# Layer normalisation, full attention, stacked local windowed attention layers and gated mix

A Trainium2 kernel in raw Bass, and a series of changes to it. Each change is traced through the code, then its result is given.

The kernel keeps activations as 128 feature rows by 8 blocks of 512 tokens in SBUF and runs normalisation, attention, local-stack and gated-mix passes over them. In `attention_pass` each engine runs the same `program` of units, in which one block is projected and split, another has its row maxima taken, and a third is scored, exponentiated and multiplied by its values. Queries and keys are split into three bf16 parts, stored to a DRAM scratch and reloaded as stacked rows for the score products. `local_stack` works in four chunks of four heads per block, with the chunks of one block overlapping those of the block before. Within a pass the engines are ordered by semaphores: a `Tally` counts what an engine has waited for, and `settle` subtracts those counts so that the next unit starts from low values.

## The inputs

The reference program's inputs, by name, type and shape:

~~~text
L0_attn_x: float32 [8, 512, 128]
L0_attn_Wq: float32 [128, 128]
L0_attn_bq: float32 [128]
L0_attn_Wk: float32 [128, 128]
L0_attn_bk: float32 [128]
L0_attn_Wv: float32 [128, 128]
L0_attn_bv: float32 [128]
L0_attn_Wo: float32 [128, 128]
L0_attn_bo: float32 [128]
L0_ffn_Wqkv: float32 [6, 128, 3072]
L0_ffn_q_scale: float32 [6, 64]
L0_ffn_k_scale: float32 [6, 64]
L0_ffn_Wo: float32 [6, 1024, 128]
L0_ffn_ln_g: float32 [6, 128]
L0_ffn_ln_b: float32 [6, 128]
L0_ffn_W1: float32 [6, 128, 682]
L0_ffn_b1: float32 [6, 682]
L0_ffn_W2: float32 [6, 341, 128]
L0_ffn_b2: float32 [6, 128]
L1_attn_Wq: float32 [128, 128]
L1_attn_bq: float32 [128]
L1_attn_Wk: float32 [128, 128]
L1_attn_bk: float32 [128]
L1_attn_Wv: float32 [128, 128]
L1_attn_bv: float32 [128]
L1_attn_Wp: float32 [128, 128]
L1_attn_bp: float32 [128]
L1_ffn_W_r: float32 [128, 128]
L1_ffn_W_k: float32 [128, 128]
L1_ffn_W_v: float32 [128, 128]
L1_ffn_mu_r: float32 [128]
L1_ffn_mu_k: float32 [128]
~~~

## The kernel

This version passes the check below. Parts that the changes do not touch are left out, as marked.

~~~python
import math
from contextlib import ExitStack, contextmanager
import numpy as np
import concourse.bass as bass
from concourse import mybir
F32 = mybir.dt.float32
BF16 = mybir.dt.bfloat16
I32 = mybir.dt.int32
ALU = mybir.AluOpType
ACT = mybir.ActivationFunctionType
AX = mybir.AxisListType
D = 128
NB = 8
T = 512
NT = T // 128
LN_EPS = 1e-5
H = 16
HD = D // H
SPLIT = 3
KROWS = SPLIT * SPLIT * HD
ROWS = KROWS + SPLIT
VW = 32
DEPTH = 6
DH = 64
HALF = DH // 2
INNER = H * DH
WIN = 32
NC = 4
CH = H // NC
KC = T + WIN
DI = int(D * 4 * 2 / 3)
FCH = [128, 128, DI - 256]
MASKED = -1e37
QK_SCALE = 8.0
NVEC = 13
RSQRT_MAGIC = float(0x5F3759DF)
class Tally:
    def __init__(self):
        self.used = {}
    def next(self, sem, n=1):
        count = self.used.get(sem.name, (sem, 0))[1] + n
        self.used[sem.name] = (sem, count)
        return count
    def settle(self, eng):
        for sem, count in self.used.values():
            if count:
                eng.sem_inc(sem, -count)
        self.used = {}
@contextmanager
def semaphore_set(nc, prefix):
    with ExitStack() as ctx:
        taken = []
        def sem(name):
            taken.append(ctx.enter_context(nc.semaphore(f"{prefix}_{name}")))
            return taken[-1]
        yield sem
        with nc.Block() as block:
            @block.sync
            def _(sp):
                for s in taken:
                    sp.sem_clear(s)
# ... lines 62 to 75 left out
def layernorm_pass(nc, name, C, src, dst_parts):
    with ExitStack() as ctx:
        def sb(n, shape, dt=F32):
            return ctx.enter_context(nc.sbuf_tensor(f"{name}_{n}", shape, dt))
# ... lines 80 to 85 left out
        mean_ps = [ctx.enter_context(nc.psum_tensor(f"{name}_mean{i}", [D, T], F32)) for i in range(2)]
        var_ps = ctx.enter_context(nc.psum_tensor(f"{name}_varp", [D, NB * NT], F32))
        bc_ps = [ctx.enter_context(nc.psum_tensor(f"{name}_bc{i}", [D, T], F32)) for i in range(2)]
# ... lines 89 to 92 left out
        def _(pe):
            def mean(b):
                if b >= 2:
                    pe.wait_ge(centred, b - 1)
                nc.tensor.matmul(mean_ps[b % 2][:], C["inv"][:], src[:, b, :], start=True, stop=True).then_inc(mean_ready, 1)
            mean(0)
            for b in range(NB):
# ... lines 100 to 115 left out
        def _(act):
            for b in range(NB):
                act.wait_ge(centred, b + 1)
                if b >= 2:
                    act.wait_ge(var_ready, b - 1)
                nc.scalar.activation(sq[:, b % 2, :], xc[:, b, :], ACT.Square).then_inc(squared, 1)
        @block.vector
        def _(v):
            tally = Tally()
            for b in range(NB):
                v.wait_ge(mean_ready, b + 1)
                nc.vector.tensor_tensor(xc[:, b, :], src[:, b, :], mean_ps[b % 2][:], ALU.subtract).then_inc(centred, 1)
            v.wait_ge(var_ready, NB)
            nc.vector.tensor_scalar(var[:], var_ps[:], LN_EPS, None, ALU.add).then_inc(step, 1)
# ... lines 130 to 136 left out
def attention_pass(nc, name, C, x, xn, w, rope):
    wq_d, bqkv_d, wk_d, wv_d, bv_d, wo_d, bo_d = w
    with ExitStack() as ctx:
        def sb(n, shape, dt=F32):
            return ctx.enter_context(nc.sbuf_tensor(f"{name}_{n}", shape, dt))
# ... lines 142 to 150 left out
        qk = sb("qk", [D, 2, T])
        parts = sb("parts", [D, SPLIT, 2, T], BF16)
        left = sb("left", [D, 2, T])
        qs = [sb(f"qs{i}", [ROWS, H, T], BF16) for i in range(2)]
        ks = [sb(f"ks{i}", [ROWS, H, T], BF16) for i in range(2)]
# ... lines 156 to 158 left out
        rleft = sb("rleft", [H // 2, T])
        rparts = sb("rparts", [H // 2, SPLIT, T], BF16)
        pt = [sb(f"pt{i}", [D, 4, T]) for i in range(2)]
        oe = sb("oe", [D, T])
# ... lines 163 to 165 left out
        scratch = [nc.dram_tensor(f"{name}_scr{i}", [2, SPLIT, D, T], BF16).ap() for i in range(2)]
        rscratch = [nc.dram_tensor(f"{name}_rscr{i}", [SPLIT, H // 2, T], BF16).ap() for i in range(2)]
        pair = [ctx.enter_context(nc.psum_tensor(f"{name}_pair{i}", [D, 2, T], F32)) for i in range(2)]
        st = [ctx.enter_context(nc.psum_tensor(f"{name}_st{i}", [D, T], F32)) for i in range(2)]
        op = [ctx.enter_context(nc.psum_tensor(f"{name}_o{i}", [D, T], F32)) for i in range(2)]
# ... lines 171 to 174 left out
        v_ready = sem("vps")
        pair_act = sem("pair_act")
        pair_dve = [sem("pair_dve0"), sem("pair_dve1")]
        qk_ready = sem("qkready")
        turned = sem("turned")
        sin_ready = sem("sinr")
        rotated = sem("rotated")
        qk_split = sem("qksplit")
        pool_step, dve_step = sem("pstep"), sem("dstep")
        rest_ready = sem("rest")
        scratch_full = sem("scrf")
        qs_used = [sem("qsused0"), sem("qsused1")]
        qs_full = [sem("qsf0"), sem("qsf1")]
        s_ready = sem("sready")
        rows_ps = sem("rowsps")
        rows_ready = sem("rowsr")
        rows_split = sem("rowss")
        rscratch_full = sem("rscrf")
        rows_full = [sem("rowsf0"), sem("rowsf1")]
# ... lines 194 to 205 left out
        SC = HD ** -0.5
        def program(eng, unit):
            unit(1, 0, None, None, None)
            unit(0, 1, 0, None, None)
            unit(1, 2, 1, 0, None)
            with eng.Fori(0, NB // 2 - 2) as i:
                unit(0, 2 * i + 3, 2 * i + 2, 2 * i + 1, 2 * i)
                unit(1, 2 * i + 4, 2 * i + 3, 2 * i + 2, 2 * i + 1)
            unit(0, NB - 1, NB - 2, NB - 3, NB - 4)
            unit(1, None, NB - 1, NB - 2, NB - 3)
            unit(0, None, None, NB - 1, NB - 2)
            unit(1, None, None, None, NB - 1)
        @block.sync
        def _(sp):
            for dst, src in ((wq, wq_d), (wk, wk_d), (wv, wv_d), (wo, wo_d)):
                sp.dma_start(dst[:], src).then_inc(loaded_pe, 16)
            sp.dma_start(bqk[:], bqkv_d).then_inc(loaded_act, 16)
            if rope is not None:
                sp.dma_start(turn[:], rope[2]).then_inc(loaded_pe, 16)
                sp.dma_start(sin[:], rope[1]).then_inc(loaded_dve, 16)
                sp.dma_start(cos[:], rope[0]).then_inc(loaded_pool, 16)
            sp.dma_start(bo[:], bo_d).then_inc(loaded_dve, 16)
            sp.dma_start(bv[:], bv_d.partition_broadcast(D)).then_inc(loaded_dve, 16)
            sp.wait_ge(ones_ready, 2)
            def unit(par, s, m, e, f):
                seen = Tally()
                def load_heads(half, p):
                    h = slice(8 * half, 8 * half + 8)
                    for i in range(SPLIT):
                        r = i * SPLIT * HD
                        sp.dma_start(ks[p][r:r + SPLIT * HD, h, :],
                                     scratch[p][1].rearrange("j (e h) t -> (j e) h t", e=HD)[:, h, :]).then_inc(qs_full[half], 16)
                        for j in range(SPLIT):
                            r = (i * SPLIT + j) * HD
                            sp.dma_start(qs[p][r:r + HD, h, :],
                                         scratch[p][0, i].rearrange("(e h) t -> e h t", e=HD)[:, h, :]).then_inc(qs_full[half], 16)
                def load_rows(half, p):
                    sp.wait_ge(rows_split, seen.next(rows_split))
                    sp.dma_start(rscratch[half].rearrange("s h t -> h s t"), rparts[:]).then_inc(rscratch_full, 16)
                    sp.wait_ge(rscratch_full, seen.next(rscratch_full, 16))
                    sp.sem_inc(rparts_free, 1)
                    sp.dma_start(qs[p][KROWS:ROWS, 8 * half:8 * half + 8, :], rscratch[half]).then_inc(rows_full[half], 16)
# ... lines 248 to 253 left out
                if s is not None:
                    sp.wait_ge(qk_split, seen.next(qk_split))
                    for i in range(SPLIT):
                        sp.dma_start(scratch[1 - par][:, i].rearrange("a d t -> d a t"), parts[:, i]).then_inc(scratch_full, 16)
                    sp.wait_ge(scratch_full, seen.next(scratch_full, SPLIT * 16))
                    if e is not None:
                        sp.wait_ge(qs_used[0], seen.next(qs_used[0]))
# ... lines 261 to 265 left out
        @block.gpsimd
        def _(pool):
            for i in range(2):
                nc.gpsimd.memset(ks[1 - i][64:ROWS], 1.0).then_inc(pool_step, 1)
            pool.wait_ge(pool_step, 2)
            pool.sem_inc(pool_step, -2)
            pool.sem_inc(ones_ready, 2)
            if rope is not None:
                pool.wait_ge(loaded_pool, 16)
            def unit(par, s, m, e, f):
                seen = Tally()
                def split_rows(wait):
                    pool.wait_ge(rows_ready, seen.next(rows_ready))
                    if wait:
                        pool.wait_ge(rparts_free, seen.next(rparts_free))
                    for i in range(SPLIT):
                        last = nc.gpsimd.tensor_copy(rparts[:, i, :], rows[:] if i == 0 else rleft[:])
                        if i < SPLIT - 1:
                            last.then_inc(pool_step, 1)
                            pool.wait_ge(pool_step, seen.next(pool_step))
                            nc.gpsimd.tensor_tensor(rleft[:], rows[:] if i == 0 else rleft[:], rparts[:, i, :],
                                                    ALU.subtract).then_inc(pool_step, 1)
                            pool.wait_ge(pool_step, seen.next(pool_step))
                    last.then_inc(rows_split, 1)
                    pool.drain().then_inc(rows_used, 1)
                if e is not None:
                    split_rows(True)
                if rope is not None and s is not None:
                    pool.wait_ge(qk_ready, seen.next(qk_ready))
                    pool.wait_ge(sin_ready, seen.next(sin_ready))
                    for a in range(2):
                        nc.gpsimd.tensor_tensor(qk[:, a, :], qk[:, a, :], cos[:], ALU.mult).then_inc(pool_step, 1)
                    for a in range(2):
                        pool.wait_ge(pool_step, seen.next(pool_step))
                        last = nc.gpsimd.tensor_tensor(qk[:, a, :], qk[:, a, :], rs[:, a, :], ALU.add)
                    last.then_inc(rotated, 1)
                if m is not None:
                    split_rows(e is not None)
                seen.settle(pool)
            program(pool, unit)
        @block.scalar
        def _(act):
            act.wait_ge(loaded_act, 16)
            def unit(par, s, m, e, f):
                seen = Tally()
                before = 0 if f is None else 2
                def exponentials(n, r):
                    act.wait_ge(st_ready, seen.next(st_ready))
                    if r == 0 and n - 1 + before > 0:
                        act.wait_ge(pv_done, n - 1 + before)
                    nc.scalar.activation(pt[n % 2][:, r, :], st[r % 2][:], ACT.Exp, scale=SC).then_inc(exp_done, 1)
                def output_copy(count, g):
                    act.wait_ge(pv_done, count)
                    nc.scalar.activation(oe[:], op[g % 2][:], ACT.Copy).then_inc(oe_ready, 1)
                def rows_copy(wait):
                    act.wait_ge(rows_ps, seen.next(rows_ps))
                    if wait:
                        act.wait_ge(rows_used, seen.next(rows_used))
                    nc.scalar.activation(rows[:], pair[0][0:H // 2, 0, :], ACT.Copy).then_inc(rows_ready, 1)
                    act.drain().then_inc(pair_act, 1)
                for n in range(H):
                    if e is not None:
                        for r in range(3):
                            exponentials(n, r)
                    if n == 1 and e is not None:
                        rows_copy(True)
                    if n == 1 and m is not None:
                        nc.scalar.activation(xs[:], xn[:, m, :], ACT.Copy).then_inc(xs_ready, 1)
                    if n == 2 and f is not None:
                        act.wait_ge(of_ps, seen.next(of_ps))
                        nc.scalar.activation(of[:], pair[0][:, 0, :], ACT.Copy).then_inc(of_ready, 1)
                    if n == 4 and s is not None:
                        act.wait_ge(proj_ready, seen.next(proj_ready))
                        nc.scalar.activation(qk[:, 0, :], pair[0][:, 0, :], ACT.Identity, bias=bqk[:, 0:1])
                        nc.scalar.activation(qk[:, 1, :], pair[0][:, 1, :], ACT.Identity, bias=bqk[:, 1:2]).then_inc(qk_ready, 1)
                        act.drain().then_inc(pair_act, 1)
                    if n == 9 and m is not None:
# ... lines 343 to 347 left out
                    if f is not None and n == 0:
                        output_copy(2, 3)
                seen.next(pv_done, before + (H - 2 if e is not None else 0))
                seen.settle(act)
            program(act, unit)
        @block.vector
        def _(v):
            for i in range(2):
                nc.vector.memset(vt[i][:], 0.0).then_inc(dve_step, 1)
            v.wait_ge(dve_step, 2)
            for i in range(2):
                nc.vector.memset(vt[i][:, :, :, HD:HD + 1], 1.0).then_inc(dve_step, 1)
            v.wait_ge(dve_step, 4)
            v.sem_inc(dve_step, -4)
            v.wait_ge(loaded_dve, 32 if rope is None else 48)
            def unit(par, s, m, e, f):
                seen = Tally()
                def normalise(g):
                    v.wait_ge(otr_ready, seen.next(otr_ready))
                    o = pair[1][:, 0, :].rearrange("p (t r c) -> p t r c", t=NT, r=4)
                    nc.vector.reciprocal(rsum[:], o[:, :, :, HD]).then_inc(dve_step, 1)
                    v.wait_ge(dve_step, seen.next(dve_step))
                    nc.vector.tensor_tensor(ot[:, :, 4 * HD * g:4 * HD * (g + 1)].rearrange("p t (r e) -> p t r e", r=4),
                                            o[:, :, :, 0:HD], rsum[:].unsqueeze(3).to_broadcast([D, NT, 4, HD]),
                                            ALU.mult).then_inc(pair_dve[1], 1)
                def split(i):
                    src = qk if i == 0 else left
                    if i > 0:
                        v.wait_ge(rest_ready, seen.next(rest_ready))
                    last = nc.vector.tensor_copy(parts[:, i], src[:])
                    if i == SPLIT - 1:
                        last.then_inc(qk_split, 1)
                    else:
                        last.then_inc(dve_step, 1)
                        v.wait_ge(dve_step, seen.next(dve_step))
                        nc.vector.tensor_tensor(left[:], src[:], parts[:, i], ALU.subtract).then_inc(rest_ready, 1)
                def maxima(n, i):
                    v.wait_ge(s_ready, seen.next(s_ready))
                    nc.vector.tensor_reduce(out=nmax[:, n, 2 * i:2 * i + 2], in_=pair[i][:], op=ALU.max,
                                            axis=AX.X, negate=True).then_inc(pair_dve[i], 1)
                first_split = 5 if rope is None else 8
                for n in range(H):
                    if m is not None:
                        maxima(n, 0)
                    if f is not None and n == 1:
                        normalise(3)
                    if m is not None and n == 2:
                        v.wait_ge(v_ready, seen.next(v_ready))
                        nc.vector.tensor_tensor(vt[par][:, :, :, 0:HD], pair[1][:, 0, :].rearrange("p (k h e) -> p k h e", k=NT, e=HD),
                                                bv[:].rearrange("p (h e) -> p h e", e=HD).unsqueeze(1).to_broadcast([D, NT, H, HD]),
                                                ALU.add).then_inc(pair_dve[1], 1)
                    if f is not None and n == 3:
# ... lines 400 to 402 left out
                    if e is not None and n in (5, 9, 13):
                        normalise(n // 4 - 1)
                    if s is not None and rope is not None and n == 6:
                        v.wait_ge(turned, seen.next(turned))
                        for a in range(2):
                            last = nc.vector.tensor_tensor(rs[:, a, :], pair[1][:, a, :], sin[:], ALU.mult)
                        last.then_inc(sin_ready, 1)
                        v.drain().then_inc(pair_dve[1], 1)
                    if m is not None:
                        maxima(n, 1)
                    if s is not None and n - first_split in range(SPLIT):
                        if n == first_split:
                            ready = qk_ready if rope is None else rotated
                            v.wait_ge(ready, seen.next(ready))
                        split(n - first_split)
                seen.settle(v)
            program(v, unit)
        @block.tensor
        def _(pe):
            pe.wait_ge(loaded_pe, 64 if rope is None else 80)
            due = {0: None, 1: None}
            def unit(par, s, m, e, f):
                seen = Tally()
                before = 0 if f is None else 4
                def read(i):
                    if due[i] is not None:
                        pe.wait_ge(due[i], seen.next(due[i]))
                    due[i] = None
                def claim(i, released_by):
                    read(i)
                    due[i] = released_by
                def scores(n, r):
                    k, h, kt = 4 * n + r, 4 * (n // 4) + r, n % 4
                    if k - 1 + before > 0:
                        pe.wait_ge(exp_done, k - 1 + before)
                    nc.tensor.matmul(st[r % 2][:], ks[1 - par][0:ROWS, h, 128 * kt:128 * kt + 128], qs[1 - par][0:ROWS, h, :],
                                     start=True, stop=True).then_inc(st_ready, 1)
                def pv(n, buf, count):
                    pe.wait_ge(exp_done, count)
                    for r in range(4):
                        last = nc.tensor.matmul(op[(n // 4) % 2][32 * r:32 * r + 32, :], vt[buf][:, n % 4, 4 * (n // 4) + r, :],
                                                pt[n % 2][:, r, :], start=(n % 4 == 0), stop=(n % 4 == 3), skip_group_check=True)
                    last.then_inc(pv_done, 1)
                def maxima(n, i):
                    claim(i, pair_dve[i])
                    for j in range(2):
                        q0 = 128 * (2 * i + j)
                        last = nc.tensor.matmul(pair[i][:, j, :], qs[par][0:KROWS, n, q0:q0 + 128], ks[par][0:KROWS, n, :],
                                                start=True, stop=True)
                    last.then_inc(s_ready, 1)
                def transposed_output():
                    pe.wait_ge(oe_ready, seen.next(oe_ready))
                    claim(1, pair_dve[1])
                    for t in range(NT):
                        last = nc.tensor.transpose(pair[1][:, 0, 128 * t:128 * t + 128], oe[:, 128 * t:128 * t + 128], C["ident"][:])
                    last.then_inc(otr_ready, 1)
                def row_maxima(half):
                    claim(0, pair_act)
                    if m is None:
                        read(1)
                    for t in range(NT):
                        last = nc.tensor.transpose(pair[0][0:H // 2, 0, 128 * t:128 * t + 128],
                                                   nmax[:, 8 * half:8 * half + 8, t], C["ident"][:])
                    last.then_inc(rows_ps, 1)
                for n in range(H):
                    if n % 8 == 0:
                        half = n // 8
                        if e is not None:
                            if half == 1:
                                pe.wait_ge(rows_full[1], seen.next(rows_full[1], 16))
                            else:
                                pe.wait_ge(rows_full[0], seen.next(rows_full[0], 16))
                        if m is not None:
                            pe.wait_ge(qs_full[half], seen.next(qs_full[half], SPLIT * (SPLIT + 1) * 16))
                    if e is not None:
                        scores(n, 0)
# ... lines 479 to 497 left out
                    if n in (5, 9, 13) and e is not None:
                        transposed_output()
                    if n == 6 and rope is not None and s is not None:
                        if m is None:
                            read(0)
# ... lines 503 to 537 left out
def local_stack(nc, C, xs, A):
    with ExitStack() as ctx:
        def sb(n, shape, dt=F32):
            return ctx.enter_context(nc.sbuf_tensor(f"l_{n}", shape, dt))
# ... lines 542 to 562 left out
        NSS = NT * 2 * CH
# ... lines 564 to 576 left out
        R = [ctx.enter_context(nc.psum_tensor(f"l_r{i}", [D, 2, T], F32)) for i in range(4)]
# ... lines 578 to 582 left out
        S = {n: sem(n) for n in names}
# ... lines 584 to 586 left out
            def layer(par, l, last=False):
                body(par, l, "last layer" if last else "layer", 0, NB - 1)
                with eng.Fori(1, NB) as b:
                    body(par, l, None, b, b - 1)
# ... lines 591 to 598 left out
        def live(c, lag, b, prev):
            return b is not None if c >= lag else prev is not None
        @block.sync
        def _(sp):
# ... lines 603 to 605 left out
            def load_early(p, l):
                sp.dma_start(wqkv[p][:], A["wqkv"][l]).then_inc(wqkv_full[p], 16)
                sp.dma_start(qkvec[p][:], A["vec"][l][:, 0:4]).then_inc(qkvec_full[p], 16)
            def load_late(l):
                sp.dma_start(wo[:], A["wo"][l]).then_inc(S["late_pe"], 16)
                sp.dma_start(w1[:], A["w1"][l]).then_inc(S["late_pe"], 16)
                sp.dma_start(w2[:], A["w2"][l]).then_inc(S["late_pe"], 16)
                sp.dma_start(vec[:], A["vec"][l]).then_inc(S["late_dve"], 16)
                sp.dma_start(vec_act[:], A["vec"][l]).then_inc(S["late_act"], 16)
            load_early(0, 0)
            load_late(0)
            def body(par, l, start, b, prev):
# ... lines 618 to 641 left out
                if start and prev is not None:
                    sp.wait_ge(S["late_free"], seen.next(S["late_free"]))
                    load_late(l)
                seen.settle(sp)
            layers(sp, body)
        @block.gpsimd
        def _(pool):
            def body(par, l, start, b, prev):
                seen = Tally()
                for c in range(NC):
                    buf = c % 2
                    if b is not None:
                        for a in range(2):
                            pool.wait_ge(S["rq_ready"], seen.next(S["rq_ready"]))
                            nc.gpsimd.tensor_tensor(u[buf][2 * a][:], t[0][:], t[1][:], ALU.subtract)
                            nc.gpsimd.tensor_tensor(u[buf][2 * a + 1][:], t[2][:], t[3][:], ALU.add).then_inc(S["ra_ready"], 1)
                        nc.gpsimd.tensor_tensor(sqs[0][:], sq[0][:, 0, :], sq[0][:, 1, :], ALU.add)
                        nc.gpsimd.tensor_tensor(sqs[1][:], sq[1][:, 0, :], sq[1][:, 1, :], ALU.add).then_inc(S["sq_sum"], 1)
                        pool.drain().then_inc(S["sq_free"], 1)
                    if live(c, 2, b, prev):
                        pool.wait_ge(S["rec_ready"], seen.next(S["rec_ready"]))
                        nc.gpsimd.tensor_tensor(p[:], p[:], srec[:].unsqueeze(2).to_broadcast([D, NT * CH, 2 * WIN]),
                                                ALU.mult).then_inc(S["pn_ready"], 1)
                seen.settle(pool)
            layers(pool, body)
        @block.scalar
        def _(act):
            act.sem_inc(S["sq_free"], 1)
            def body(par, l, start, b, prev):
# ... lines 671 to 675 left out
                for c in range(NC):
# ... lines 677 to 689 left out
                    if live(c, 1, b, prev) or (c == 3 and prev is not None):
                        act.wait_ge(S["rn_ready"], seen.next(S["rn_ready"]))
                        if live(c, 1, b, prev):
                            nc.scalar.activation(rnx[:], rn[:, 0:NSS].unsqueeze(2).to_broadcast([D, NSS, HALF]), ACT.Copy)\
                                .then_inc(S["rnx_ready"], 1)
                        else:
                            act.sem_inc(S["rnx_ready"], 1)
                    if c == 3 and b is not None and not start:
# ... lines 698 to 700 left out
                        nc.scalar.activation(p[:], p[:], ACT.Exp, scale=QK_SCALE).then_inc(S["p_ready"], 1)
                    if c == 3 and prev is not None:
                        act.wait_ge(S["xng_ready"], seen.next(S["xng_ready"]))
                        nc.scalar.activation(xnf[:], xng[:], ACT.Identity, bias=vec_act[:, 9:10]).then_inc(S["xnf_ready"], 1)
                    if live(c, 3, b, prev):
                        act.wait_ge(S["pv_ready"], seen.next(S["pv_ready"]))
                        cc = (c - 3) % NC
                        nc.scalar.activation(ot[:, 2 * cc:2 * cc + 2, :], R[1][:], ACT.Copy).then_inc(S["ot_ready"], 1)
                    if c == 3 and prev is not None:
                        for i, n in enumerate(FCH):
                            act.wait_ge(S["g_ready"], seen.next(S["g_ready"]))
                            nc.scalar.activation(hid[i][0:n, :], R[(2, 3, 0)[i]][0:n, 0, :], ACT.Gelu,
                                                 bias=vec_act[0:n, 10 + i:11 + i]).then_inc(S["gelu_ready"], 1)
                seen.settle(act)
            layers(act, body)
        @block.vector
        def _(v):
            v.wait_ge(S["mask_full"], 16)
            nc.vector.tensor_copy(mask[:], p[:].rearrange("p a b -> p (a b)").rearrange("p (a b) -> p a b", a=2))
# ... lines 720 to 722 left out
            nc.vector.memset(pbd[:], 0.0)
            for c in range(NC):
                nc.vector.memset(vp[c][:], 0.0)
            v.drain().then_inc(S["init"], 1)
            v.wait_ge(S["consts_dve"], 16)
            unread = {"ra": 0}
            def body(par, l, start, b, prev):
# ... lines 730 to 735 left out
                def halves_of_pool():
                    if unread["ra"]:
                        v.wait_ge(S["ra_ready"], seen.next(S["ra_ready"]))
                        unread["ra"] = 0
                def rotate(a):
                    halves_of_pool()
                    src, cos, sin = R[a], tab[:, 2 * a, :], tab[:, 2 * a + 1, :]
                    for i, (half, table) in enumerate(((0, cos), (1, sin), (1, cos), (0, sin))):
                        last = nc.vector.scalar_tensor_tensor(out=t[i][:], in0=src[:, half, :], scalar=qkvec[par][:, 2 * a + half:2 * a + half + 1],
                                                              in1=table, op0=ALU.mult, op1=ALU.mult)
                    last.then_inc(S["rq_ready"], 1)
                    unread["ra"] = 1
                    v.drain().then_inc(S["r0_dve"] if a == 0 else S["r1_dve"], 1)
                def transpose_p(c):
                    if live(c, 3, b, prev):
                        v.wait_ge(S["pt_free"], seen.next(S["pt_free"]))
                        v.wait_ge(S["pn_ready"], seen.next(S["pn_ready"]))
                        nc.vector.transpose(pt[:], p[:].rearrange("p a b -> p (a b)")).then_inc(S["pt_ready"], 1)
                for c in range(NC):
# ... lines 755 to 757 left out
                    if c == 3 and prev is not None:
# ... lines 759 to 763 left out
                        v.wait_ge(S["mean_ready"], seen.next(S["mean_ready"]))
                        nc.vector.tensor_tensor(xcn[:], xs[:, prev, 0:T], R[2][:, 1, :], ALU.subtract).then_inc(S["centred"], 1)
                    if b is not None:
                        v.wait_ge(S["q_dve"], seen.next(S["q_dve"]))
# ... lines 768 to 785 left out
                    if live(c, 2, b, prev):
# ... lines 787 to 790 left out
                        nc.vector.tensor_tensor(p[:], sc, smax[:].unsqueeze(2).to_broadcast([D, NT * CH, 2 * WIN]),
                                                ALU.subtract).then_inc(S["t_ready"], 1)
                        v.drain().then_inc(S["r3_dve"], 1)
                    if has_var:
# ... lines 795 to 811 left out
                        nc.vector.reciprocal(srec[:], ssum[:]).then_inc(S["rec_ready"], 1)
                    if c == 3:
                        if prev is not None:
                            for i, n in enumerate(FCH):
                                v.wait_ge(S["a_ready"], seen.next(S["a_ready"]))
                                v.wait_ge(S["gelu_ready"], seen.next(S["gelu_ready"]))
                                nc.vector.scalar_tensor_tensor(out=hid[i][0:n, :], in0=R[(2, 3, 0)[i]][0:n, 1, :],
                                                               scalar=vec[0:n, 5 + i:6 + i], in1=hid[i][0:n, :],
                                                               op0=ALU.add, op1=ALU.mult).then_inc(S["h_ready"], 1)
                            v.wait_ge(S["f_ready"], seen.next(S["f_ready"]))
                            nc.vector.scalar_tensor_tensor(out=xs[0:64, prev, 0:T], in0=R[2][0:64, 0, :], scalar=vec[0:64, 8:9],
                                                           in1=xs[0:64, prev, 0:T], op0=ALU.add, op1=ALU.add)
                            nc.vector.scalar_tensor_tensor(out=xs[64:128, prev, 1:T + 1], in0=R[2][64:128, 0, :], scalar=vec[64:128, 8:9],
                                                           in1=xs[64:128, prev, 1:T + 1], op0=ALU.add, op1=ALU.add).then_inc(S["ffn_done"], 1)
                            if start:
                                v.drain().then_inc(S["late_free"], 1)
                        else:
                            v.sem_inc(S["ffn_done"], 1)
                seen.settle(v)
            layers(v, body)
        @block.tensor
        def _(pe):
# ... lines 834 to 837 left out
            def body(par, l, start, b, prev):
# ... lines 839 to 844 left out
                def read(i):
                    for n in due[i]:
                        pe.wait_ge(S[n], seen.next(S[n]))
                    due[i] = []
                def claim(i, *released_by):
                    read(i)
                    due[i] = list(released_by)
                def output_products(first, last):
                    for j in range(first, last):
                        product = nc.tensor.matmul(R[2][:, 0, :], wo[:, j, :], ot[:, j, :], start=(j == 0), stop=(j == INNER // D - 1),
                                                   skip_group_check=True)
                    return product
                for c in range(NC):
# ... lines 858 to 868 left out
                    if c == 3 and prev is not None:
                        read(1)
                        output_products(2 * NC - 2, 2 * NC).then_inc(S["wo_ready"], 1)
                    if b is not None:
                        claim(1, "r1_dve")
# ... lines 874 to 937 left out
                    if c == 2 and prev is not None:
                        if b is None:
                            read(1)
                        claim(2)
                        output_products(0, 2 * NC - 2)
                    if live(c, 3, b, prev):
                        claim(1, "ot_ready")
                        cc = (c - 3) % NC
                        pe.wait_ge(S["vp_full"], seen.next(S["vp_full"], 32))
                        pe.wait_ge(S["pbd_full"], seen.next(S["pbd_full"], 64))
                        for h in range(CH):
                            q = 64 * (h % 2)
                            for g in range(NT):
                                for half, vv in enumerate((vp[cc], va[cc])):
                                    o = ((g * CH + h) * 2 + half) * WIN
                                    last = nc.tensor.matmul(R[1][q:q + 64, h // 2, 128 * g:128 * g + 128], vv[:, g, DH * h:DH * h + DH],
                                                            pbd[:, :, o:o + WIN], start=(half == 0), stop=(half == 1))
                        last.then_inc(S["pv_ready"], 1)
                    if c == 3 and prev is not None:
                        pe.wait_ge(S["xnf_ready"], seen.next(S["xnf_ready"]))
                        o = 0
                        for i, n in enumerate(FCH):
                            r = R[(2, 3, 0)[i]]
                            claim((2, 3, 0)[i])
                            for half in ((1, 0) if i == len(FCH) - 1 else (0, 1)):
                                w = o if half else DI + o
                                nc.tensor.matmul(r[0:n, half, :], w1[:, w:w + n], xnf[:], start=True,
                                                 stop=True).then_inc(S["a_ready" if half else "g_ready"], 1)
                            o += n
                        for i, n in enumerate(FCH):
                            pe.wait_ge(S["h_ready"], seen.next(S["h_ready"]))
                            last = nc.tensor.matmul(R[2][:, 0, :], w2[0:n, i, :], hid[i][0:n, :], start=(i == 0), stop=(i == 2))
                        last.then_inc(S["f_ready"], 1)
                        due[2] = ["ffn_done"]
                    if c == 3 and prev is None:
                        for i in (0, 2, 3):
                            read(i)
                        due[2] = ["ffn_done"]
                if b is None:
                    for i in range(4):
                        read(i)
                seen.settle(pe)
            layers(pe, body)
def gated_mix_pass(nc, C, x, xn, wr_d, wk_d, wv_d, mu_d, out):
    with ExitStack() as ctx:
        def sb(n, shape, dt=F32):
            return ctx.enter_context(nc.sbuf_tensor(f"d_{n}", shape, dt))
# ... lines 985 to 992 left out
        r_ps, k_ps, v_ps = ([ctx.enter_context(nc.psum_tensor(f"d_{n}{p}", [D, T], F32)) for p in range(2)] for n in "rkv")
# ... lines 994 to 999 left out
        def _(sp):
            for dst, src in ((wr, wr_d), (wk, wk_d), (wv, wv_d)):
                sp.dma_start(dst[:], src).then_inc(w_pe, 16)
            sp.dma_start(mu[:], mu_d).then_inc(w_dve, 16)
            with sp.Fori(0, NB // 2) as i:
                for p in range(2):
                    sp.wait_ge(out_ready, p + 1)
                    sp.dma_start(out[:, 2 * i + p, :], res[p][:]).then_inc(stored, 16)
                sp.sem_inc(out_ready, -2)
                sp.wait_ge(stored, 32)
                sp.sem_inc(stored, -32)
                sp.sem_inc(res_free, 1)
# ... lines 1012 to 1063 left out
def make_constants(nc, C):
    with ExitStack() as ctx:
        step = ctx.enter_context(semaphore_set(nc, "const"))("step")
        block = ctx.enter_context(nc.Block())
        @block.gpsimd
        def _(pool):
            nc.gpsimd.memset(C["ident"][:], 0.0).then_inc(step, 1)
            nc.gpsimd.memset(C["inv"][:], 1.0 / D)
            pool.wait_ge(step, 1)
            nc.gpsimd.affine_select(out=C["ident"][:], in_=C["ident"][:], compare_op=ALU.not_equal, fill=1.0, base=0,
                                    pattern=[[-1, D]], channel_multiplier=1)
def run_in_block(nc, name, engine, work):
    with ExitStack() as ctx:
        done = ctx.enter_context(semaphore_set(nc, name))("done")
        block = ctx.enter_context(nc.Block())
        if engine == "sync":
            @block.sync
            def _(eng):
                work(eng, done)
        else:
            @block.vector
            def _(eng):
                work(eng, done)
def model(nc, A, out):
    with ExitStack() as ctx:
        C = {"ident": ctx.enter_context(nc.sbuf_tensor("ident", [D, D], F32)),
             "inv": ctx.enter_context(nc.sbuf_tensor("inv", [D, D], F32))}
# ... lines 1091 to 1093 left out
        x_kept = nc.dram_tensor("x_kept", [D, NB, T], F32).ap()
        xs = ctx.enter_context(nc.sbuf_tensor("xs", [D, NB, T + 1], F32))
        def copy(name, dst, src):
            def work(sp, done):
                sp.dma_start(dst, src).then_inc(done, 16)
                sp.wait_ge(done, 16)
            run_in_block(nc, name, "sync", work)
        def skewed(b):
            return [(slice(0, 64), xs[0:64, b, 0:T]), (slice(64, 128), xs[64:128, b, 1:T + 1])]
        def attend(name, x, w, rope):
            with ExitStack() as c1:
                xn = c1.enter_context(nc.sbuf_tensor(f"{name}_xn", [D, NB, T], F32))
                layernorm_pass(nc, f"{name}_ln", C, x, lambda b: [(slice(0, D), xn[:, b, :])])
                attention_pass(nc, name, C, x, xn, w, rope)
        with ExitStack() as c1:
            x = c1.enter_context(nc.sbuf_tensor("x_first", [D, NB, T], F32))
# ... lines 1110 to 1113 left out
        def zero_before(v, done):
            nc.vector.memset(xs[64:128, :, 0:1], 0.0).then_inc(done, 1)
            v.wait_ge(done, 1)
        run_in_block(nc, "zero_before", "vector", zero_before)
        local_stack(nc, C, xs, A)
        x = ctx.enter_context(nc.sbuf_tensor("x_second", [D, NB, T], F32))
        copy("fetch", x[:], x_kept)
        def add_stack(v, done):
            for b in range(NB):
                for q, y in skewed(b):
                    nc.vector.tensor_tensor(x[q, b, :], x[q, b, :], y, ALU.add).then_inc(done, 1)
            v.wait_ge(done, 2 * NB)
# ... lines 1126 to 1128 left out
        xn = ctx.enter_context(nc.sbuf_tensor("d_xn", [D, NB, T + 1], F32))
        def zero_first(v, done):
            nc.vector.memset(xn[:, :, 0:1], 0.0).then_inc(done, 1)
            v.wait_ge(done, 1)
# ... lines 1133 to 1135 left out
def rope_tables(n, width):
    inv = np.float32(1.0) / np.float32(10000.0) ** (np.arange(0, width, 2, dtype=np.float32) / np.float32(width))
    freqs = np.arange(n, dtype=np.float32)[:, None] * inv[None, :].astype(np.float32)
    return np.cos(freqs).astype(np.float32), np.sin(freqs).astype(np.float32)
def layouts(inputs):
# ... lines 1141 to 1166 left out
    for i, n in enumerate(("L0_ffn_q_scale", "L0_ffn_k_scale")):
        for half in range(2):
            vec[:, :, 2 * i + half] = np.tile(g[n][:, HALF * half:HALF * half + HALF], (1, CH))
# ... lines 1170 to 1182 left out
    a["tab"] = np.stack([np.tile((m * f).T, (CH, 1)) for f in (scale, inv) for m in (cos, sin)], axis=1)
# ... lines 1184 to 1187 left out
    a["mask"] = np.concatenate([np.tile(m, (1, CH)) for m in tiles], axis=1).astype(np.float32) * np.float32(MASKED)
# ... lines 1189 to 1192 left out
def kernel(**inputs):
    import concourse.bacc as bacc
    from concourse.bass_utils import run_bass_kernel_spmd
    nc = bacc.Bacc("TRN2", target_bir_lowering=False, num_devices=1)
    arrays = layouts(inputs)
    aps = {k: nc.dram_tensor(f"in_{k}", v.shape, mybir.dt.from_np(v.dtype), kind="ExternalInput").ap()
           for k, v in arrays.items()}
    out = nc.dram_tensor("out", (D, NB * T), F32, kind="ExternalOutput").ap()
    model(nc, aps, out)
    r = run_bass_kernel_spmd(nc, [{f"in_{k}": v for k, v in arrays.items()}], core_ids=[0])
    return np.ascontiguousarray(np.asarray(r.results[0]["out"]).T.reshape(NB, T, D))
~~~

## The check

Each version is built for the chip and then run in the instruction-level simulator with its race detector on. The run must end, and the outputs must be finite and agree with the reference within bounds. A version can fail by a data race (a PSUM bank conflict among them), a semaphore race, a deadlock, NaN or inf, wrong values, a read of memory that it has not written, or a refusal by the build. The simulator fills memory that was never written with NaN and refuses most reads of bytes that still belong to an earlier tile.

## Change 1, to the kernel above

~~~diff
--- before.py
+++ after.py
@@ -181,7 +181,7 @@
         rotated = sem("rotated")
         qk_split = sem("qksplit")
         pool_step, dve_step = sem("pstep"), sem("dstep")
-        rest_ready = sem("rest")
+        split_step = sem("splitstep")
         scratch_full = sem("scrf")
         qs_used = [sem("qsused0"), sem("qsused1")]
         qs_full = [sem("qsf0"), sem("qsf1")]
@@ -324,6 +324,8 @@
                     nc.scalar.activation(rows[:], pair[0][0:H // 2, 0, :], ACT.Copy).then_inc(rows_ready, 1)
                     act.drain().then_inc(pair_act, 1)
                 for n in range(H):
+                    if n == H - 2:
+                        seen.settle(act)
                     if e is not None:
                         for r in range(3):
                             exponentials(n, r)
@@ -370,23 +372,24 @@
                     nc.vector.tensor_tensor(ot[:, :, 4 * HD * g:4 * HD * (g + 1)].rearrange("p t (r e) -> p t r e", r=4),
                                             o[:, :, :, 0:HD], rsum[:].unsqueeze(3).to_broadcast([D, NT, 4, HD]),
                                             ALU.mult).then_inc(pair_dve[1], 1)
-                def split(i):
+                def split(k):
+                    i = k // 2
                     src = qk if i == 0 else left
-                    if i > 0:
-                        v.wait_ge(rest_ready, seen.next(rest_ready))
-                    last = nc.vector.tensor_copy(parts[:, i], src[:])
-                    if i == SPLIT - 1:
-                        last.then_inc(qk_split, 1)
+                    if k > 0:
+                        v.wait_ge(split_step, seen.next(split_step))
+                    if k % 2 == 0:
+                        last = nc.vector.tensor_copy(parts[:, i], src[:])
                     else:
-                        last.then_inc(dve_step, 1)
-                        v.wait_ge(dve_step, seen.next(dve_step))
-                        nc.vector.tensor_tensor(left[:], src[:], parts[:, i], ALU.subtract).then_inc(rest_ready, 1)
+                        last = nc.vector.tensor_tensor(left[:], src[:], parts[:, i], ALU.subtract)
+                    last.then_inc(qk_split if k == 2 * SPLIT - 2 else split_step, 1)
                 def maxima(n, i):
                     v.wait_ge(s_ready, seen.next(s_ready))
                     nc.vector.tensor_reduce(out=nmax[:, n, 2 * i:2 * i + 2], in_=pair[i][:], op=ALU.max,
                                             axis=AX.X, negate=True).then_inc(pair_dve[i], 1)
-                first_split = 5 if rope is None else 8
+                split_slots = (4, 5, 6, 7, 8) if rope is None else (8, 8, 9, 10, 11)
                 for n in range(H):
+                    if n == H - 2:
+                        seen.settle(v)
                     if m is not None:
                         maxima(n, 0)
                     if f is not None and n == 1:
@@ -410,11 +413,13 @@
                         v.drain().then_inc(pair_dve[1], 1)
                     if m is not None:
                         maxima(n, 1)
-                    if s is not None and n - first_split in range(SPLIT):
-                        if n == first_split:
-                            ready = qk_ready if rope is None else rotated
-                            v.wait_ge(ready, seen.next(ready))
-                        split(n - first_split)
+                    if s is not None and n == split_slots[0]:
+                        ready = qk_ready if rope is None else rotated
+                        v.wait_ge(ready, seen.next(ready))
+                    if s is not None:
+                        for k, slot in enumerate(split_slots):
+                            if slot == n:
+                                split(k)
                 seen.settle(v)
             program(v, unit)
         @block.tensor
@@ -707,6 +712,7 @@
                         cc = (c - 3) % NC
                         nc.scalar.activation(ot[:, 2 * cc:2 * cc + 2, :], R[1][:], ACT.Copy).then_inc(S["ot_ready"], 1)
                     if c == 3 and prev is not None:
+                        seen.settle(act)
                         for i, n in enumerate(FCH):
                             act.wait_ge(S["g_ready"], seen.next(S["g_ready"]))
                             nc.scalar.activation(hid[i][0:n, :], R[(2, 3, 0)[i]][0:n, 0, :], ACT.Gelu,
@@ -818,6 +824,7 @@
                                 nc.vector.scalar_tensor_tensor(out=hid[i][0:n, :], in0=R[(2, 3, 0)[i]][0:n, 1, :],
                                                                scalar=vec[0:n, 5 + i:6 + i], in1=hid[i][0:n, :],
                                                                op0=ALU.add, op1=ALU.mult).then_inc(S["h_ready"], 1)
+                            seen.settle(v)
                             v.wait_ge(S["f_ready"], seen.next(S["f_ready"]))
                             nc.vector.scalar_tensor_tensor(out=xs[0:64, prev, 0:T], in0=R[2][0:64, 0, :], scalar=vec[0:64, 8:9],
                                                            in1=xs[0:64, prev, 0:T], op0=ALU.add, op1=ALU.add)
@@ -964,6 +971,7 @@
                                 nc.tensor.matmul(r[0:n, half, :], w1[:, w:w + n], xnf[:], start=True,
                                                  stop=True).then_inc(S["a_ready" if half else "g_ready"], 1)
                             o += n
+                        seen.settle(pe)
                         for i, n in enumerate(FCH):
                             pe.wait_ge(S["h_ready"], seen.next(S["h_ready"]))
                             last = nc.tensor.matmul(R[2][:, 0, :], w2[0:n, i, :], hid[i][0:n, :], start=(i == 0), stop=(i == 2))
~~~

The change divides `split` into five steps chained by `split_step`, places them by `split_slots`, and adds earlier `settle` calls on the scalar, vector and tensor engines. Two things are to be checked: whether each added `settle` subtracts only counts already waited for, leaving absolute waits such as those on `pv_done` valid, and whether `split_step` orders every access to `left` and `parts` in the new slots.

`Tally.settle` subtracts what `next` has counted and empties the tally. In the printed scalar `unit`, every `seen.next` inside the loop is the argument of an `act.wait_ge`; `pv_done` is counted only after the loop, so the waits for `n - 1 + before` at `n` 14 and 15 meet a `pv_done` that has not been reduced. With `m` set, the vector engine's `s_ready` has been awaited 28 times by `n == 14`. In `local_stack`, `read` calls `next` only when it waits, so a pending entry of `due` is not subtracted. Semaphore and tally drop by the same number, and each later threshold names the same event.

Steps 0 to 3 each raise `split_step` once; steps 1 to 4 wait for 1 to 4. Step 1 writes `left` after `parts[:, 0]` exists, step 2 copies `left`, step 3 rewrites it after that copy, and step 4 reads the result and raises `qk_split`, on which the sync engine's stores wait. The slots end at 8 or 11, below 14, so all four counts are awaited before the settle. Without `rope` the wait on `qk_ready` moves from `n == 5` to `n == 4`, after both `maxima` of that `n`, and the scalar engine raises `qk_ready` at its own `n == 4`.

Verdict: it passes the check.

Result: the version passed the check.

## Change 2, to the kernel above

~~~diff
--- before.py
+++ after.py
@@ -181,7 +181,6 @@
         rotated = sem("rotated")
         qk_split = sem("qksplit")
         pool_step, dve_step = sem("pstep"), sem("dstep")
-        rest_ready = sem("rest")
         scratch_full = sem("scrf")
         qs_used = [sem("qsused0"), sem("qsused1")]
         qs_full = [sem("qsf0"), sem("qsf1")]
@@ -373,14 +372,14 @@
                 def split(i):
                     src = qk if i == 0 else left
                     if i > 0:
-                        v.wait_ge(rest_ready, seen.next(rest_ready))
+                        v.wait_ge(dve_step, seen.next(dve_step))
                     last = nc.vector.tensor_copy(parts[:, i], src[:])
                     if i == SPLIT - 1:
                         last.then_inc(qk_split, 1)
                     else:
                         last.then_inc(dve_step, 1)
                         v.wait_ge(dve_step, seen.next(dve_step))
-                        nc.vector.tensor_tensor(left[:], src[:], parts[:, i], ALU.subtract).then_inc(rest_ready, 1)
+                        nc.vector.tensor_tensor(left[:], src[:], parts[:, i], ALU.subtract).then_inc(dve_step, 1)
                 def maxima(n, i):
                     v.wait_ge(s_ready, seen.next(s_ready))
                     nc.vector.tensor_reduce(out=nmax[:, n, 2 * i:2 * i + 2], in_=pair[i][:], op=ALU.max,
~~~

The change removes the semaphore `rest_ready` and lets `split` signal and await its subtraction into `left` through `dve_step`, which `normalise` also uses. Two things are to be checked: whether the wait on `dve_step` in a later `split` is met only after the subtraction has written `left`, and whether the wait in `normalise` is met only after its reciprocal has written `rsum`.

With `rope` set, `first_split` is 8. In `unit(1, 2, 1, 0, None)`, `normalise(0)` at `n == 5` raises `dve_step` to 1 and awaits 1. At `n == 8` the copy of `split(0)` raises it to 2 and is awaited; the subtraction into `left` raises it to 3 and is not awaited there. At `n == 9` the reciprocal of `normalise(1)` makes it 4. `split(1)`, later in that iteration, waits for 4. Only these four increments exist by then, so its wait covers the write of `left`.

`normalise(1)` stands between the two splits. Its reciprocal is the fourth increment, but the tally was at 2, so its own `v.wait_ge(dve_step, seen.next(dve_step))` asks for 3. The subtraction alone supplies 3. The multiply that reads `rsum` can therefore start with nothing tying it to the reciprocal. The Trainium skill's page "VectorE: DVE Perf Modes" says that a Vector instruction can read stale data from the one just before it when no semaphore wait separates them. The read of `rsum` is a data race.

Verdict: it fails with a data race.

Result: the version failed with a data race.

~~~text
RaceCondition: Single-core race (core 0)
READ(a1_rsum) without proper synchronization with prior op WRITE(a1_rsum) which is DVE instruction #6635, but this READ is only synchronized with DVE instructions through #6633.
Prior Instruction I-15297 : DVE Reciprocal wait:S[a1_otr]>=2 out=[dt.float32@a1_rsum_set:[[16, 128], [1, 16]]] in=[dt.float32@a1_pair1_set+8:[[1024, 128], [32, 16]]]  update:S[a1_dstep]++1
Current Instruction I-15299 : DVE TensorTensor wait:S[a1_dstep]>=3 out=[dt.float32@a1_ot_set+32:[[512, 128], [128, 4], [1, 32]]] in=[dt.float32@a1_pair1_set:[[1024, 128], [32, 16], [1, 8]], dt.float32@a1_rsum_set:[[16, 128], [1, 16], [0, 8]]] op=AluOpType.mult  update:S[a1_pair_dve1]++1
~~~

## Change 3, to the kernel above

~~~diff
--- before.py
+++ after.py
@@ -658,6 +658,8 @@
                         nc.gpsimd.tensor_tensor(sqs[0][:], sq[0][:, 0, :], sq[0][:, 1, :], ALU.add)
                         nc.gpsimd.tensor_tensor(sqs[1][:], sq[1][:, 0, :], sq[1][:, 1, :], ALU.add).then_inc(S["sq_sum"], 1)
                         pool.drain().then_inc(S["sq_free"], 1)
+                    if c == NC - 1:
+                        seen.settle(pool)
                     if live(c, 2, b, prev):
                         pool.wait_ge(S["rec_ready"], seen.next(S["rec_ready"]))
                         nc.gpsimd.tensor_tensor(p[:], p[:], srec[:].unsqueeze(2).to_broadcast([D, NT * CH, 2 * WIN]),
~~~

The change adds a `seen.settle(pool)` to the gpsimd body of `local_stack` in the last chunk, before the wait on `rec_ready`. Two things are to be checked: whether the last wait on `rec_ready`, counted from the emptied tally, is met only by the last reciprocal into `srec`, and whether the counts of `rq_ready` and `rec_ready` subtracted there have all been waited for.

In the gpsimd `body`, `live(c, 2, b, prev)` tests `prev` in chunks 0 and 1 and `b` in chunks 2 and 3. With both set, `rec_ready` has been awaited three times when the new call runs in chunk 3. The call subtracts 3 and empties the tally, so the last wait asks for 1. The semaphore then holds the number of reciprocals less 3, and reaching 1 takes the fourth reciprocal into `srec`. With `prev` unset the tally holds 1, and the remaining threshold of 1 takes the second reciprocal. With `b` unset it holds 2, and no wait on `rec_ready` follows.

With `b` set, `rq_ready` is awaited twice per chunk, always before the new line, so in chunk 3 the tally holds 8, all of them reached, and no wait on it follows in that body. Both `seen.next` expressions are arguments of `pool.wait_ge`, so no count enters the tally without a wait. The subtraction is relative: a reciprocal that arrives early stays in the value. The closing settle takes back the last 1, which makes 8 and 4 per full body.

Verdict: it passes the check.

Result: the version passed the check.
